# A change to a kernel

A Trainium2 kernel in raw Bass. Each change is traced through the code before it is run; then its result is given, and at the end why.

## The inputs

The reference program's inputs, by name, type and shape:

~~~text
x: float32 [8, 128, 256]
fside_S2_0: float32 [128]
ctx_2048: float32 [8, 128, 256]
L0_attn_Wq: float32 [256, 256]
L0_attn_Wk: float32 [256, 64]
L0_attn_Wv: float32 [256, 64]
L0_attn_Wo: float32 [256, 256]
L0_xattn_k: float32 [16, 256]
L0_ffn_w1: float32 [1024, 256]
L0_ffn_w2: float32 [1024, 256]
L0_ffn_w3: float32 [256, 1024]
~~~

## The kernel

This version passes the check below. Parts that the changes do not touch are left out, as marked.

~~~python
import concourse.bass as bass
import concourse.mybir as mybir
from contextlib import ExitStack
F32 = mybir.dt.float32
BF16 = mybir.dt.bfloat16
F16 = mybir.dt.float16
I8 = mybir.dt.int8
ALU = mybir.AluOpType
ACT = mybir.ActivationFunctionType
AX = mybir.AxisListType
P = 128
B = 8
C = 256
CK = C // P
NH, NKV, HD = 16, 4, 16
GRP = NH // NKV
QKW = (NH + NKV) * HD
QKVW = QKW + NKV * HD
PARTS = 6
AUG = 6
STK = PARTS * HD + AUG
VP = 3
VA = HD + 1
NV = 5
NRING = 4
G, NI = 16, 8
U = 4
FF = 1024
FK = FF // P
QG = 64
QB = 127.0
LN_EPS = 1e-5
Q_EPS = 1e-5
EXP_LIFT, X_LIFT, H_LIFT = 7, 11, 8
T_COS, T_SIN, T_ID, T_MASK, T_AUG, T_SEL = 0, QKW, 2 * QKW, 2 * QKW + P, 2 * QKW + 2 * P, 2 * QKW + 2 * P + (NH + NKV) * AUG
T_END = T_SEL + NH
def at_step(stage, b, *which):
    if 0 <= b < B:
        stage(b, *which)
STATS_GROUPS = (slice(0, 1), slice(1, 2), slice(2, 4), slice(4, B))
def stats_group(b):
    return [n for n, seqs in enumerate(STATS_GROUPS) if seqs.start <= b < seqs.stop][0]
def decoder_layer(nc, x, ctx_t, skip, filt, wqkv, wo, w1t, w2t, w3t, table, out):
    with ExitStack() as stack:
        def sb(name, shape, dt=F32):
            return stack.enter_context(nc.sbuf_tensor(name, shape, dt))
        sems = {}
        def sem(name):
            if name not in sems:
                sems[name] = stack.enter_context(nc.semaphore(name))
            return sems[name]
# ... lines 52 to 67 left out
        raw = sb("raw", [P, 2, QKVW])
        rot_a = sb("rot_a", [P, QKW])
        rot_b = sb("rot_b", [P, QKW])
        rot = sb("rot", [P, 2, QKW])
        rest = sb("rest", [P, 2, QKW])
        qk = [sb(f"qk{i}", [P, NH + NKV, STK], BF16) for i in range(2)]
        vrest = sb("vrest", [P, 2, NKV, HD])
        vaug = sb("vaug", [P, NV, NKV, VP, VA], BF16)
        qT = sb("qT", [P, 2, NH, P], BF16)
        kT = sb("kT", [P, 2, NKV, P], BF16)
        nmax = sb("nmax", [P, 2, NH])
        nm_parts = sb("nm_parts", [P, 2, P], BF16)
        nmT = sb("nmT", [P, 2, P], BF16)
        pT = sb("pT", [P, NH, P])
        pTh = sb("pTh", [P, 2, NH, P], F16)
        pTl = sb("pTl", [P, 2, NH, P], F16)
        osum = sb("osum", [P, 2, NH, VA])
        rl = sb("rl", [P, 2, NH])
        at = sb("at", [P, 2, C])
        atT = sb("atT", [P, 2, CK, P])
# ... lines 88 to 109 left out
        NX, NF = C // QG, FF // QG
# ... lines 111 to 126 left out
        xq = rest[:, :, 0:C]
        xhi = sb("xhi", [P, 2, CK, P], F16)
        xlo = sb("xlo", [P, 2, CK, P], F16)
        gate = pT[:, :, :].rearrange("p (u h) t -> p u (h t)", u=2)
        hid = pTh[:, :, :, :].rearrange("p u h t -> p (u h t)").bitcast(F32).rearrange("p (u f) -> p u f", u=2)
        hq = kv[:, :, :, :, :, :].rearrange("p u k b i j -> p u (k b i j)")
        ham = sb("ham", [P, 2, NF])
        hrc = sb("hrc", [P, 2, NF])
# ... lines 135 to 146 left out
        ident = tab[:, T_ID:T_ID + P]
        ring = stack.enter_context(nc.psum_tensor("ring", [P, NRING, 512], F32))
        pq = stack.enter_context(nc.psum_tensor("pq", [P, 2 * 512], BF16))
        pt = stack.enter_context(nc.psum_tensor("pt", [P, 512], F32))
        pproj = stack.enter_context(nc.psum_tensor("pproj", [P, 512], F32))
        pacc = stack.enter_context(nc.psum_tensor("pacc", [P, 512], F32))
        pt_bf = pt[:, :].bitcast(BF16)
        block = stack.enter_context(nc.Block())
        def split(t, n):
            return t.rearrange("p (g e) -> p g e", g=n)
        def repeat(t):
            return t[:, :].rearrange("p (o k) -> p o k", o=1).broadcast_to([P, GRP, P])
        def conv_bank(b):
            return ring[:, b, :] if b < NRING else pt
        def hidden_banks(b):
            return (ring[:, 0, :], ring[:, 1, :]) if b == B - 1 else (pq[:, :].bitcast(F32), pproj[:, :])
        def down_bank(b):
            return pt if b == B - 2 else pacc
        def over(t, n):
            return t.rearrange("p (g o) -> p g o", o=1).broadcast_to([P, t.shape[1], n])
        @block.sync
        def _(sp):
# ... lines 169 to 180 left out
            with sp.Fori(1, G // U) as n:
                for u in range(U):
                    sp.wait_ge(sem("conv_done"), n * (CK * U) + CK * (u + 1 - U))
                    src = filt[bass.ds(n * U + u, 1), :, :].rearrange("o p c -> (o p) c")
                    sp.dma_start(toep[:, u, :], src).then_inc(sem(f"toep_in{u}"), 16)
            for b in range(B):
                sp.wait_ge(sem("out_ready"), b + 1)
# ... lines 188 to 191 left out
        def _(pe):
            mm, tr = nc.tensor.matmul, nc.tensor.transpose
            def t_x(b):
                u = b % 2
                pe.wait_ge(sem("xn_ready"), b + 1)
                if b >= 1:
                    pe.wait_ge(sem("raw_ready"), b)
                if b >= 5:
                    pe.wait_ge(sem("osum_ready"), 2 * (b - 4))
                for k in range(CK):
                    last = tr(pproj[:, k * P:(k + 1) * P], xn[:, u, k * P:(k + 1) * P], ident)
                last.then_inc(sem("xnT_ps"), 1)
            owner = []
            def pt_owner(name, value):
                owner[:] = [(name, value)]
            def pt_free(e):
                for name, value in owner:
                    e.wait_ge(sem(name), value)
            def qkv(b):
                u = b % 2
                pe.wait_ge(sem("xnT_ready"), b + 1)
                if b == 0:
                    pe.wait_ge(sem("wqkv_in"), 16)
                for k in range(CK):
                    last = mm(pproj[:, 0:QKVW], xnT[:, u, k, :], wqkv_s[:, k, :], start=(k == 0), stop=(k == CK - 1))
                last.then_inc(sem("qkv_ps"), 1)
            def t_q(b, r):
                u = b % 2
# ... lines 220 to 228 left out
            def t_k(b):
                u = b % 2
                pt_free(pe)
                for g in range(NKV):
                    last = tr(pt_bf[0:STK, g * P:(g + 1) * P], qk[u][:, NH + g, :], ident_bf[:, :])
                last.then_inc(sem("kT_ps"), 1)
                pt_owner("kT_ready", b + 1)
# ... lines 236 to 242 left out
                    pe.wait_ge(sem("exp_done"), 2 * (b - 1) + r + 1)
# ... lines 244 to 251 left out
            def t_m(b):
                u = b % 2
                pe.wait_ge(sem("nm_ready"), 2 * (b + 1))
                pt_free(pe)
                tr(pt_bf[:, 0:P], nm_parts[:, u, :], ident_bf[:, :]).then_inc(sem("nmT_ps"), 1)
                pt_owner("nmT_ready", b + 1)
            def scores_t(b, r):
# ... lines 259 to 262 left out
                for j in range(2):
# ... lines 264 to 267 left out
                    for i in range(GRP):
                        last = mm(bank[:, i * P:(i + 1) * P], sel_bf[:, g * GRP + i, :], nmT[:, u, :],
                                  start=False, stop=(i == GRP - 1))
                last.then_inc(sem("scoresT_ps"), 1)
            def values(b, r):
                u = b % 2
                if r == 0:
                    pe.wait_ge(sem("vhi_ready"), b + 1)
                    pe.wait_ge(sem("vmid_ready"), b + 1)
                    pe.wait_ge(sem("vlow_ready"), b + 1)
                    if b >= 1:
                        pe.wait_ge(sem("x2_ready"), b)
                else:
                    pe.wait_ge(sem("raw_ready"), min(b + 5, B))
                if b == B - 1 and r == 1:
                    pe.wait_ge(sem("last_pl_ready"), 1)
                else:
                    pe.wait_ge(sem("pl_ready"), 2 * b + r + 1)
                bank = (pacc, pproj)[r]
                for i in range(8):
                    h = 8 * r + i
                    for part in (pTh, pTl):
                        last = mm(bank[:, i * VP * VA:(i + 1) * VP * VA], part[:, u, h, :],
                                  vaug[:, b % NV, h // GRP, :, :].rearrange("p c d -> p (c d)"),
                                  start=(part is pTh), stop=(part is pTl))
                last.then_inc(sem("values_ps"), 1)
            def t_a(b):
                u = b % 2
                pe.wait_ge(sem("at_ready"), b + 1)
                for k in range(CK):
                    last = tr(pacc[:, k * P:(k + 1) * P], at[:, u, k * P:(k + 1) * P], ident)
                last.then_inc(sem("atT_ps"), 1)
            def project(b):
                u = b % 2
                pe.wait_ge(sem("atT_ready"), b + 1)
                if b == 0:
                    pe.wait_ge(sem("wo_in"), 16)
                for k in range(CK):
                    last = mm(pacc[:, 0:C], atT[:, u, k, :], wo_s[:, k, :], start=(k == 0), stop=(k == CK - 1))
                last.then_inc(sem("proj_ps"), 1)
            def t_v(b):
                u = b % 2
                pe.wait_ge(sem("vn_ready"), b + 1)
                pt_free(pe)
                for k in range(CK):
                    last = tr(pt[:, k * P:(k + 1) * P], vn[:, u, k * P:(k + 1) * P], ident)
                last.then_inc(sem("vT_ps"), 1)
                pt_owner("vT_ready", b + 1)
            pe.wait_ge(sem("table_in"), 16)
# ... lines 317 to 338 left out
            for s in range(1, B + 2):
# ... lines 340 to 343 left out
                    at_step(t_v, s - 3)
                at_step(qkv, s + 3)
                at_step(t_m, s)
                at_step(values, s - 1, 0)
                at_step(scores_t, s, 0)
                at_step(t_q, s + 1, 0)
                at_step(t_k, s + 1)
                at_step(values, s - 1, 1)
                if s == B:
                    t_v(B - 2)
                at_step(scores_t, s, 1)
# ... lines 355 to 358 left out
            t_v(B - 1)
            pe.wait_ge(sem("exp_done"), 2 * B)
            def conv(n, u, later):
                pe.wait_ge(sem(f"toep_in{u}"), n * 16 + 16)
# ... lines 363 to 375 left out
            pe.wait_ge(sem("x2_ready"), B)
# ... lines 377 to 396 left out
            def t_xq(b):
                u = b % 2
                pe.wait_ge(sem("xq_ready"), b + 1)
                if b == 0:
                    pe.wait_ge(sem("vT_ready"), B)
                pt_free(pe)
                for k in range(CK):
                    last = mm(pt[:, k * P:(k + 1) * P], xq[:, u, k * P:(k + 1) * P], ident, is_transpose=True,
                              start=(k == 0), stop=(k == CK - 1))
                last.then_inc(sem("xqT_ps"), 1)
            def less_xhi(b):
                u = b % 2
                pe.wait_ge(sem("xhi_ready"), b + 1)
                mm(pt[:, 0:C], neg_ident_bf[:, :], xhi[:, u, :, :].rearrange("p k t -> p (k t)"), start=False, stop=True,
                   skip_group_check=True)\
                    .then_inc(sem("xlo_ps"), 1)
                pt_owner("xlo_ready", b + 1)
# ... lines 414 to 439 left out
                    pe.wait_ge(sem("raw_ready"), B)
# ... lines 441 to 446 left out
            def less_hhi(b):
                u = b % 2
                for j in range(2):
                    pe.wait_ge(sem("hhi_ready"), 2 * b + j + 1)
                    mm(hidden_banks(b)[j], neg_ident_bf[:, :], hhi[:, u, 4 * j:4 * j + 4, :].rearrange("p k t -> p (k t)"),
                       start=False, stop=True, skip_group_check=True).then_inc(sem("hlo_ps"), 1)
# ... lines 453 to 482 left out
        def _(act):
            copy = nc.scalar.copy
            act.dma_start(tab[:, :], table).then_inc(sem("table_in"), 16)
            def e_x(b):
                u = b % 2
                act.wait_ge(sem("xnT_ps"), b + 1)
                if b >= 2:
                    act.wait_ge(sem("qkv_ps"), b - 1)
                copy(xnT[:, u, :, :].rearrange("p k t -> p (k t)"), pproj[:, 0:C]).then_inc(sem("xnT_ready"), 1)
            def e_qkv(b):
                u = b % 2
                act.wait_ge(sem("qkv_ps"), b + 1)
                if b >= 2:
                    act.wait_ge(sem("rot_ready"), b - 1)
                    act.wait_ge(sem("vrest_ready"), b - 1)
                copy(raw[:, u, :], pproj[:, 0:QKVW]).then_inc(sem("raw_ready"), 1)
            def v_hi(b):
                act.wait_ge(sem("raw_ready"), b + 1)
                if b == 0:
                    act.wait_ge(sem("vaug_ones"), 2)
                if b >= NV:
                    act.wait_ge(sem("values_ps"), 2 * (b - NV + 1))
                copy(vaug[:, b % NV, :, 0, 0:HD], split(raw[:, b % 2, QKW:QKVW], NKV)).then_inc(sem("vhi_ready"), 1)
            def v_mid(b):
                act.wait_ge(sem("vrest_ready"), b + 1)
                copy(vaug[:, b % NV, :, 1, 0:HD], vrest[:, b % 2, :, :]).then_inc(sem("vmid_ready"), 1)
            def hi_parts(b):
                u = b % 2
                act.wait_ge(sem("rot_ready"), b + 1)
                if b == 0:
                    act.wait_ge(sem("aug_ready"), 2)
                if b >= 2:
                    act.wait_ge(sem("kT_ps"), b - 1)
                    act.wait_ge(sem("qT_ps"), 2 * (b - 1))
                q = split(rot[:, u, 0:NH * HD], NH)
                k = split(rot[:, u, NH * HD:QKW], NKV)
                dst = qk[u][:, 0:NH, 0:3 * HD].rearrange("p h (s d) -> p h s d", s=3)
                copy(dst, q.rearrange("p h (o d) -> p h o d", o=1).broadcast_to([P, NH, 3, HD])).then_inc(sem("hi_ready"), 1)
                kd = qk[u][:, NH:NH + NKV, :]
                copy(kd[:, :, 0:HD], k).then_inc(sem("hi_ready"), 1)
                copy(kd[:, :, 3 * HD:4 * HD], k).then_inc(sem("k_hi_ready"), 1)
                copy(kd[:, :, 5 * HD:6 * HD], k).then_inc(sem("k_hi_ready"), 1)
            def mids(b):
                u = b % 2
                act.wait_ge(sem("rest_ready"), b + 1)
                q = split(rest[:, u, 0:NH * HD], NH)
                k = split(rest[:, u, NH * HD:QKW], NKV)
                dst = qk[u][:, 0:NH, 3 * HD:5 * HD].rearrange("p h (s d) -> p h s d", s=2)
                copy(dst, q.rearrange("p h (o d) -> p h o d", o=1).broadcast_to([P, NH, 2, HD]))\
                    .then_inc(sem("mid_ready"), 1)
                kd = qk[u][:, NH:NH + NKV, :]
                copy(kd[:, :, HD:2 * HD], k).then_inc(sem("mid_ready"), 1)
                copy(kd[:, :, 4 * HD:5 * HD], k).then_inc(sem("k_mid_ready"), 1)
            def e_k(b):
                u = b % 2
                act.wait_ge(sem("kT_ps"), b + 1)
                if b >= 2:
                    act.wait_ge(sem("scoresT_ps"), 2 * (b - 1))
                copy(kT[0:STK, u, :, :].rearrange("p g t -> p (g t)"), pt_bf[0:STK, 0:NKV * P]).then_inc(sem("kT_ready"), 1)
            def e_m(b):
                u = b % 2
                act.wait_ge(sem("nmT_ps"), b + 1)
                if b >= 2:
                    act.wait_ge(sem("scoresT_ps"), 2 * (b - 1))
                copy(nmT[:, u, :], pt_bf[:, 0:P]).then_inc(sem("nmT_ready"), 1)
            def exps(b, r):
                u = b % 2
                act.wait_ge(sem("scoresT_ps"), 2 * b + r + 1)
                if b >= 2:
                    act.wait_ge(sem("values_ps"), 2 * (b - 2) + r + 1)
                src = ring[:, 2 * r:2 * r + 2, :].rearrange("p g t -> p (g t)")
                nc.scalar.activation(pTh[:, u, 8 * r:8 * r + 8, :].rearrange("p h t -> p (h t)"), src, ACT.Exp)\
                    .then_inc(sem("ph_ready"), 1)
                if b >= 1:
                    act.wait_ge(sem("pl_ready"), 2 * (b - 1) + r + 1)
                nc.scalar.activation(pT[:, 8 * r:8 * r + 8, :].rearrange("p h t -> p (h t)"), src, ACT.Exp)\
                    .then_inc(sem("exp_done"), 1)
            def e_a(b):
                u = b % 2
                act.wait_ge(sem("atT_ps"), b + 1)
                if b >= 2:
                    act.wait_ge(sem("proj_ps"), b - 1)
                copy(atT[:, u, :, :].rearrange("p k t -> p (k t)"), pacc[:, 0:C]).then_inc(sem("atT_ready"), 1)
            def e_v(b):
                act.wait_ge(sem("vT_ps"), b + 1)
                copy(vT[:, :, b, :], pt[:, 0:C].rearrange("p (k t) -> p k t", k=CK)).then_inc(sem("vT_ready"), 1)
            e_x(0)
            e_qkv(0)
            v_hi(0)
            e_x(1)
            hi_parts(0)
            mids(0)
            e_qkv(1)
            v_hi(1)
            v_mid(0)
            e_k(0)
            e_x(2)
            hi_parts(1)
            mids(1)
            v_mid(1)
            e_qkv(2)
            e_m(0)
            v_hi(2)
            exps(0, 0)
            e_k(1)
            exps(0, 1)
            e_x(3)
            v_mid(2)
            hi_parts(2)
            e_qkv(3)
            v_hi(3)
            for s in range(1, B + 2):
                at_step(e_x, s + 3)
                at_step(mids, s + 1)
                at_step(hi_parts, s + 2)
                if s <= B:
                    at_step(e_v, s - 3)
                if s == B:
                    e_v(B - 2)
                at_step(e_m, s)
                at_step(e_qkv, s + 3)
                at_step(v_hi, s + 3)
                at_step(exps, s, 0)
                at_step(e_k, s + 1)
                if s == B - 1:
                    e_a(s - 1)
                at_step(exps, s, 1)
                if s != B - 1:
                    at_step(e_a, s - 1)
                at_step(v_mid, s + 2)
            e_v(B - 1)
            for n, (name, src, dst) in enumerate((("w1_in", w1f, w1s), ("w2_in", w2f, w2s), ("w3_in", w3f, w3s))):
                act.wait_ge(sem(name), 16)
# ... lines 616 to 620 left out
            def e_xq(b):
                u = b % 2
                act.wait_ge(sem("xqT_ps"), b + 1)
                if b >= 2:
                    act.wait_ge(sem("up_ps"), b - 1)
                copy(xhi[:, u, :, :].rearrange("p k t -> p (k t)"), pt[:, 0:C]).then_inc(sem("xhi_ready"), 1)
            def silu(b):
                u = b % 2
                act.wait_ge(sem("gate_ps"), b + 1)
                if b == 0:
                    act.wait_ge(sem("sw_ready"), 2)
                if b >= 2:
                    act.wait_ge(sem("hid_ready"), b - 1)
                nc.scalar.activation(gate[:, u, :], ring[:, 0:2, :].rearrange("p g t -> p (g t)"), ACT.Silu,
                                     scale=sw[:, 0:1]).then_inc(sem("gate_ready"), 1)
            def round_h(b):
                u = b % 2
                act.wait_ge(sem("hscaled"), b + 1)
                if b >= 2:
                    act.wait_ge(sem("hq_ready"), b - 1)
                copy(hi8[:, u, :], hv[:, u, :]).then_inc(sem("hround_ready"), 1)
            def e_h(b, j):
                u = b % 2
                act.wait_ge(sem("hT_ps"), 2 * b + j + 1)
                if b >= 2:
                    act.wait_ge(sem("down_ps"), b - 1)
                src = hidden_banks(b)[j]
                copy(hhi[:, u, 4 * j:4 * j + 4, :].rearrange("p k t -> p (k t)"), src).then_inc(sem("hhi_ready"), 1)
            def low_x(b):
                u = b % 2
                act.wait_ge(sem("xlo_ps"), b + 1)
                copy(xlo[:, u, :, :].rearrange("p k t -> p (k t)"), pt[:, 0:C]).then_inc(sem("xlo_ready"), 1)
            def low_h(b, j):
                u = b % 2
                act.wait_ge(sem("hlo_ps"), 2 * b + j + 1)
                src = hidden_banks(b)[j]
                copy(hlo[:, u, 4 * j:4 * j + 4, :].rearrange("p k t -> p (k t)"), src).then_inc(sem("hlo_ready"), 1)
            def norm3(b):
                u = b % 2
                act.wait_ge(sem("nb3_ready"), b + 1)
                if b >= 2:
                    act.wait_ge(sem("xq_ready"), b - 1)
                nc.scalar.activation(x3n[:, u, :], xs[:, b, :], ACT.Identity, bias=nb3[:, u:u + 1], scale=rs3[:, u:u + 1])\
                    .then_inc(sem("x3n_ready"), 1)
# ... lines 665 to 681 left out
        def _(v):
            V = nc.vector
            tt, ts = V.tensor_tensor, V.tensor_scalar
            def wait(name, value):
                v.wait_ge(sem(name), value)
            def stats1(b):
                wait(f"x_in{min(b, 2)}", 16)
                V.bn_stats(st1[:, b, :], xs[:, b, :]).then_inc(sem("st1_ready"), 1)
                wait("st1_ready", b + 1)
                V.bn_aggr(mv1[:, b, :], st1[:, b, :]).then_inc(sem("mv1_ready"), 1)
                wait("mv1_ready", b + 1)
                ts(ve1[:, b:b + 1], mv1[:, b, 1:2], LN_EPS, None, ALU.add).then_inc(sem("ve1_ready"), 1)
# ... lines 694 to 703 left out
            def norm1(b):
                u = b % 2
                wait("rs1_ready", stats_group(b) + 1)
                if b >= 2:
                    wait("xnT_ps", b - 1)
                ts(xn[:, u, :], xs[:, b, :], mv1[:, b, 0:1], rs1[:, b:b + 1], ALU.subtract, ALU.mult)\
                    .then_inc(sem("xn_ready"), 1)
            def first_cosines():
                wait("raw_ready", 1)
                tt(rot_a[:, :], raw[:, 0, 0:QKW], tab[:, T_COS:T_COS + QKW], ALU.mult).then_inc(sem("first_cos"), 1)
# ... lines 714 to 724 left out
            def rests(b):
                u = b % 2
                wait("hi_ready", 2 * (b + 1))
                tt(split(rest[:, u, :], NH + NKV), split(rot[:, u, :], NH + NKV), qk[u][:, :, 0:HD], ALU.subtract)\
                    .then_inc(sem("rest_ready"), 1)
            def lows(b):
                u = b % 2
                wait("mid_ready", 2 * (b + 1))
                r = split(rest[:, u, :], NH + NKV)
                tt(qk[u][:, 0:NH, 5 * HD:6 * HD], r[:, 0:NH, :], qk[u][:, 0:NH, 3 * HD:4 * HD], ALU.subtract)\
                    .then_inc(sem("low_ready"), 1)
                tt(qk[u][:, NH:NH + NKV, 2 * HD:3 * HD], r[:, NH:NH + NKV, :], qk[u][:, NH:NH + NKV, HD:2 * HD],
                   ALU.subtract).then_inc(sem("low_ready"), 1)
            def e_q(b, r):
                u = b % 2
                wait("qT_ps", 2 * b + r + 1)
                if b >= 2:
                    wait("scoresT_ps", 2 * (b - 1))
                V.tensor_copy(qT[0:STK, u, 8 * r:8 * r + 8, :].rearrange("p h t -> p (h t)"), pq[0:STK, :])\
                    .then_inc(sem(f"qT_ready{r}"), 1)
            def maxima(b, r):
# ... lines 746 to 749 left out
                V.tensor_reduce(nmax[:, u, 8 * r:8 * r + 8],
                                ring[:, 2 * r:2 * r + 2, :].rearrange("p g (i k) -> p (g i) k", i=GRP),
                                AX.X, ALU.max, negate=True).then_inc(sem("max_done"), 1)
                if r == 0:
                    return
# ... lines 755 to 759 left out
                V.tensor_copy(nm_parts[:, u, 0:NH], nmax[:, u, :]).then_inc(sem("nm_ready"), 1)
                wait("nm_ready", 2 * b + 1)
                tt(nm_parts[:, u, NH:2 * NH], nmax[:, u, :], nm_parts[:, u, 0:NH], ALU.subtract).then_inc(sem("nm_ready"), 1)
            def last_p_low():
                wait("exp_done", 2 * B)
                wait("values_ps", 2 * (B - 3) + 2)
                tt(pTl[:, (B - 1) % 2, 8:NH, :], pT[:, 8:NH, :], pTh[:, (B - 1) % 2, 8:NH, :], ALU.subtract)\
                    .then_inc(sem("last_pl_ready"), 1)
            def sum_values(b, r):
                u = b % 2
                wait("values_ps", 2 * b + r + 1)
                V.tensor_reduce(osum[:, u, 8 * r:8 * r + 8, :],
                                (pacc, pproj)[r][:, 0:8 * VP * VA].rearrange("p (h c d) -> p h d c", h=8, c=VP),
                                AX.X, ALU.add).then_inc(sem("osum_ready"), 1)
            def normalise(b):
                u = b % 2
                wait("osum_ready", 2 * (b + 1))
                V.reciprocal(rl[:, u, :], osum[:, u, :, HD]).then_inc(sem("rl_ready"), 1)
                wait("rl_ready", b + 1)
                if b >= 2:
                    wait("atT_ps", b - 1)
                tt(split(at[:, u, :], NH), osum[:, u, :, 0:HD], over(rl[:, u, :], HD), ALU.mult).then_inc(sem("at_ready"), 1)
            def residual2(b):
                u = b % 2
                wait("proj_ps", b + 1)
                tt(xs[:, b, :], pacc[:, 0:C], xs[:, b, :], ALU.add).then_inc(sem("x2_ready"), 1)
                wait("x2_ready", b + 1)
                V.bn_stats(st2[:, u, :], xs[:, b, :]).then_inc(sem("st2_ready"), 1)
                wait("st2_ready", b + 1)
                V.bn_aggr(mv2[:, u, :], st2[:, u, :]).then_inc(sem("mv2_ready"), 1)
                wait("mv2_ready", b + 1)
                ts(ve2[:, u:u + 1], mv2[:, u, 1:2], LN_EPS, None, ALU.add).then_inc(sem("ve2_ready"), 1)
            def norm2(b):
                u = b % 2
                wait("rs2_ready", b + 1)
                if b >= 2:
                    wait("vT_ps", b - 1)
                ts(vn[:, u, :], xs[:, b, :], mv2[:, u, 0:1], rs2[:, u:u + 1], ALU.subtract, ALU.mult)\
                    .then_inc(sem("vn_ready"), 1)
# ... lines 799 to 834 left out
            for s in range(1, B + 2):
                if s > 1:
                    at_step(maxima, s, 1)
                at_step(residual2, s - 2)
                if s == B:
                    last_p_low()
                at_step(lows, s + 1)
                at_step(norm1, s + 5)
                at_step(sum_values, s - 1, 0)
                at_step(rests, s + 2)
                at_step(rope, s + 3)
                if s == B:
                    norm2(B - 2)
                at_step(sum_values, s - 1, 1)
                at_step(e_q, s + 1, 0)
                at_step(normalise, s - 1)
                if s != B:
# ... lines 852 to 854 left out
            def skip_sums(seqs):
                wait("skv_ready", seqs.stop)
                for k in range(CK):
                    V.tensor_reduce(wsk[:, k, seqs, :], skc[:, k, seqs, :].rearrange("p b (g i) -> p b g i", i=NI),
                                    AX.X, ALU.add).then_inc(sem("wsk_ready"), 1)
            skip_sums(slice(0, B - 1))
            skip_sums(slice(B - 1, B))
# ... lines 862 to 891 left out
            def scales_x(b):
                u = b % 2
                wait("x3n_ready", b + 1)
                if b >= 2:
                    wait("xq_ready", b - 1)
                scales(xam, xrc, xsc, x3n, NX, "x", b, Q_EPS)
                wait("x_rc", b + 1)
                tt(split(xv[:, u, :], NX), split(x3n[:, u, :], NX), over(xrc[:, u, :], QG), ALU.mult)\
                    .then_inc(sem("xscaled"), 1)
            def scales(am, rc, sc, src, groups, name, b, eps):
                u = b % 2
                V.tensor_reduce(am[:, u, :], split(src[:, u, :], groups), AX.X, ALU.max, apply_absolute_value=True)\
                    .then_inc(sem(name + "_amax"), 1)
                wait(name + "_amax", b + 1)
                ts(sc[:, u, :], am[:, u, :], eps, 1.0 / QB, ALU.max, ALU.mult).then_inc(sem(name + "_sc"), 1)
                wait(name + "_sc", b + 1)
                V.reciprocal(rc[:, u, :], sc[:, u, :]).then_inc(sem(name + "_rc"), 1)
# ... lines 909 to 921 left out
            def dequant_x(b):
                u = b % 2
                wait("xscaled", b + 1)
                wait("xsc_up_ready", b + 1)
                if b >= 2:
                    wait("xqT_ps", b - 1)
                V.scalar_tensor_tensor(split(xq[:, u, :], NX), split(xv[:, u, :], NX), -QB, over(xsc_up[:, u, :], QG),
                                       ALU.max, ALU.mult).then_inc(sem("xq_ready"), 1)
            def scale_last():
                u = (B - 1) % 2
                wait("h_rc", B)
                tt(split(hi8[:, u, :], NF), split(hid[:, u, :], NF), over(hrc[:, u, :], QG), ALU.mult)\
                    .then_inc(sem("last_round"), 1)
# ... lines 935 to 945 left out
            def result(b):
                u = b % 2
                wait("down_ps", b + 1)
                wait("hout_ready", b + 1)
                if b >= 2:
                    wait(f"out_stored{u}", 16 * (b // 2))
                V.scalar_tensor_tensor(res[:, u, :], down_bank(b)[:, 0:C], hout[:, b:b + 1], xs[:, b, :], ALU.mult, ALU.add)\
                    .then_inc(sem("out_ready"), 1)
# ... lines 954 to 977 left out
        def _(gp):
            Q = nc.gpsimd
# ... lines 980 to 982 left out
            Q.memset(zero[:, :], 0.0).then_inc(sem("eps_ready"), 1)
            Q.memset(x_lift[:, :], 2.0 ** X_LIFT).then_inc(sem("eps_ready"), 1)
            Q.memset(h_lift[:, :], 2.0 ** H_LIFT).then_inc(sem("eps_ready"), 1)
            Q.memset(mean_ones[:, :], 1.0 / (C * FF)).then_inc(sem("ones_ready"), 1)
            Q.memset(vaug[:, :, :, :, :], 0.0).then_inc(sem("vaug_ones"), 1)
            gp.wait_ge(sem("vaug_ones"), 1)
            Q.memset(vaug[:, :, :, 0, HD:VA], 1.0).then_inc(sem("vaug_ones"), 1)
            gp.wait_ge(sem("half_ready"), 1)
            def rsqrt1(n):
                gp.wait_ge(sem("ve1_ready"), n + 1)
                which = STATS_GROUPS[n]
                Q.tensor_tensor(rs1[:, which], ve1[:, which], half_neg[:, which], ALU.pow).then_inc(sem("rs1_ready"), 1)
            def v_rest(b):
                gp.wait_ge(sem("vhi_ready"), b + 1)
                if b >= 2:
                    gp.wait_ge(sem("vlow_ready"), b - 1)
                Q.tensor_tensor(vrest[:, b % 2, :, :], split(raw[:, b % 2, QKW:QKVW], NKV), vaug[:, b % NV, :, 0, 0:HD],
                                ALU.subtract).then_inc(sem("vrest_ready"), 1)
            def v_low(b):
                gp.wait_ge(sem("vmid_ready"), b + 1)
                Q.tensor_tensor(vaug[:, b % NV, :, 2, 0:HD], vrest[:, b % 2, :, :], vaug[:, b % NV, :, 1, 0:HD],
                                ALU.subtract).then_inc(sem("vlow_ready"), 1)
            def p_low(b, r):
                u = b % 2
                gp.wait_ge(sem("exp_done"), 2 * b + r + 1)
                if b >= 2:
                    gp.wait_ge(sem("values_ps"), 2 * (b - 2) + r + 1)
                heads = slice(8 * r, 8 * r + 8)
                Q.tensor_tensor(pTl[:, u, heads, :], pT[:, heads, :], pTh[:, u, heads, :], ALU.subtract)\
                    .then_inc(sem("pl_ready"), 1)
            def terms(b):
                u = b % 2
                gp.wait_ge(sem("raw_ready"), b + 1)
                if b == 0:
                    gp.wait_ge(sem("table_in"), 16)
                if b >= 1:
                    gp.wait_ge(sem("rot_ready"), b)
                    Q.tensor_tensor(rot_a[:, :], raw[:, u, 0:QKW], tab[:, T_COS:T_COS + QKW], ALU.mult)\
                        .then_inc(sem("cos_terms"), 1)
                rv = raw[:, u, 0:QKW].rearrange("p (h s d) -> p h s d", s=2, d=HD // 2)
                tv = tab[:, T_SIN:T_SIN + QKW].rearrange("p (h s d) -> p h s d", s=2, d=HD // 2)
                ov = rot_b[:, :].rearrange("p (h s d) -> p h s d", s=2, d=HD // 2)
                for s in range(2):
                    Q.tensor_tensor(ov[:, :, s, :], rv[:, :, 1 - s, :], tv[:, :, s, :], ALU.mult)\
                        .then_inc(sem("sin_terms"), 1)
            def skip_sum(b):
                if b == 0:
                    gp.wait_ge(sem("ctx_in"), 16)
                    gp.wait_ge(sem("skip_in"), 16)
                Q.tensor_tensor(skc[:, :, b, :], cT[:, :, b, :],
                                skip_b[:, :].rearrange("p (o d) -> p o d", o=1).broadcast_to([P, CK, P]),
                                ALU.mult).then_inc(sem("skc_ready"), 1)
                gp.wait_ge(sem("vT_ready"), b + 1)
                gp.wait_ge(sem("skc_ready"), b + 1)
                Q.tensor_tensor(skc[:, :, b, :], skc[:, :, b, :], vT[:, :, b, :], ALU.mult).then_inc(sem("skv_ready"), 1)
            def rsqrt2(b):
                u = b % 2
                gp.wait_ge(sem("ve2_ready"), b + 1)
                if b >= 2:
                    gp.wait_ge(sem("vn_ready"), b - 1)
                Q.tensor_tensor(rs2[:, u:u + 1], ve2[:, u:u + 1], half_neg[:, 0:1], ALU.pow).then_inc(sem("rs2_ready"), 1)
            rsqrt1(0)
            rsqrt1(1)
            terms(0)
            v_rest(0)
            rsqrt1(2)
            terms(1)
            v_rest(1)
            v_low(0)
            v_low(1)
            terms(2)
            v_rest(2)
            rsqrt1(3)
            p_low(0, 0)
            p_low(0, 1)
            terms(3)
            v_rest(3)
            for s in range(1, B + 1):
                at_step(v_low, s + 1)
                at_step(terms, s + 3)
                at_step(v_rest, s + 3)
                at_step(skip_sum, s - 3)
                at_step(rsqrt2, s - 2)
                at_step(p_low, s, 0)
                if s < B - 1:
                    at_step(p_low, s, 1)
            def products(n, u, k, seqs, name):
                ch = bass.ds(n * (U * NI) + u * NI, NI)
                shape = [P, seqs.stop - seqs.start, NI, NI]
                vi = vT[:, k, seqs, ch].rearrange("p b (i o) -> p b i o", o=1).broadcast_to(shape)
                cj = cT[:, k, seqs, ch].rearrange("p b (o j) -> p b o j", o=1).broadcast_to(shape)
                Q.tensor_tensor(kv[:, u % 2, k, seqs, :, :], vi, cj, ALU.mult).then_inc(sem(name), 1)
            def group_products(n, u):
                gp.wait_ge(sem("conv_done"), n * (CK * U) + CK * (u - 1))
                for k in range(CK):
                    products(n, u, k, slice(0, B), "kv_ready")
            def skip_share(n, u):
                ch = bass.ds(n * (U * NI) + u * NI, NI)
                for k in range(CK):
                    Q.tensor_tensor(skc[:, k, :, ch], cT[:, k, :, ch],
                                    wsk[:, k, :, bass.ds(n * U + u, 1)].broadcast_to([P, B, NI]), ALU.mult)\
                        .then_inc(sem("skip_ready"), 1)
# ... lines 1085 to 1117 left out
            def scale_h(b):
                u = b % 2
                gp.wait_ge(sem("h_rc"), b + 1)
                if b >= 2:
                    gp.wait_ge(sem("hround_ready"), b - 1)
                Q.tensor_tensor(split(hv[:, u, :], NF), split(hid[:, u, :], NF), over(hrc[:, u, :], QG), ALU.mult)\
                    .then_inc(sem("hscaled"), 1)
            def lift_x(b):
                u = b % 2
                gp.wait_ge(sem("x_sc"), b + 1)
                if b >= 2:
                    gp.wait_ge(sem("xq_ready"), b - 1)
                Q.tensor_tensor(xsc_up[:, u, :], xsc[:, u, :], x_lift[:, :].broadcast_to([P, NX]), ALU.mult)\
                    .then_inc(sem("xsc_up_ready"), 1)
# ... lines 1132 to 1154 left out
def _tables(np):
# ... lines 1156 to 1169 left out
    def parts(a):
        out, rest = [], a.astype(np.float32)
        for _ in range(3):
            bits = rest.view(np.uint32)
            hi = ((bits + np.uint32(0x7FFF) + ((bits >> np.uint32(16)) & np.uint32(1))) & np.uint32(0xFFFF0000)).view(np.float32)
            out.append(hi)
            rest = (rest - hi).astype(np.float32)
        return out
# ... lines 1178 to 1186 left out
    t[:, T_AUG:T_AUG + (NH + NKV) * AUG] = aug.reshape(P, -1)
    for r in range(2 * NH):
        t[r, T_SEL + r % NH] = 1.0
    t[2 * NH, T_SEL:T_SEL + NH] = EXP_LIFT
    return t
def kernel(x, fside_S2_0, ctx_2048, L0_attn_Wq, L0_attn_Wk, L0_attn_Wv, L0_attn_Wo, L0_xattn_k,
           L0_ffn_w1, L0_ffn_w2, L0_ffn_w3):
    import numpy as np
    import concourse.bacc as bacc
    from concourse.bass_utils import run_bass_kernel_spmd
    arrays = {
        "x": np.ascontiguousarray(x),
        "ctx_t": np.ascontiguousarray(np.transpose(ctx_2048, (2, 0, 1)).reshape(C, B * P)),
        "skip": np.ascontiguousarray(fside_S2_0),
        "filt": np.ascontiguousarray(np.lib.stride_tricks.sliding_window_view(
            np.pad(np.asarray(L0_xattn_k), ((0, 0), (P - 1, 0))), C, axis=1)[:, ::-1]),
        "wqkv": np.ascontiguousarray(np.concatenate([L0_attn_Wq, L0_attn_Wk, L0_attn_Wv], axis=1)),
        "wo": np.ascontiguousarray(L0_attn_Wo),
        "w1t": np.ascontiguousarray(np.transpose(L0_ffn_w1)),
        "w2t": np.ascontiguousarray(np.transpose(L0_ffn_w2)),
        "w3t": np.ascontiguousarray(np.transpose(L0_ffn_w3)),
        "table": _tables(np),
    }
    nc = bacc.Bacc("TRN2", target_bir_lowering=False, num_devices=1)
    aps = {n: nc.dram_tensor(n, a.shape, F32, kind="ExternalInput").ap() for n, a in arrays.items()}
    out = nc.dram_tensor("out", (B, P, C), F32, kind="ExternalOutput").ap()
    decoder_layer(nc, out=out, **aps)
    r = run_bass_kernel_spmd(nc, [arrays], core_ids=[0])
    return r.results[0]["out"]
~~~

## The check

Each version is built for the chip and then run in the instruction-level simulator with its race detector on. The run must end, and the outputs must be finite and agree with the reference within bounds. A version can fail by a data race, a semaphore race, a deadlock, NaN or inf, wrong values, a read of memory that it has not written, or a refusal by the build. The simulator fills memory that was never written with NaN and refuses most reads of bytes that still belong to an earlier tile.

## Change 1, to the kernel above

~~~diff
--- before.py
+++ after.py
@@ -19,8 +19,7 @@
 PARTS = 6
 AUG = 6
 STK = PARTS * HD + AUG
-VP = 3
-VA = HD + 1
+VC = 32
 NV = 5
 NRING = 4
 G, NI = 16, 8
@@ -31,7 +30,7 @@
 QB = 127.0
 LN_EPS = 1e-5
 Q_EPS = 1e-5
-EXP_LIFT, X_LIFT, H_LIFT = 7, 11, 8
+X_LIFT, H_LIFT = 11, 8
 T_COS, T_SIN, T_ID, T_MASK, T_AUG, T_SEL = 0, QKW, 2 * QKW, 2 * QKW + P, 2 * QKW + 2 * P, 2 * QKW + 2 * P + (NH + NKV) * AUG
 T_END = T_SEL + NH
 def at_step(stage, b, *which):
@@ -71,17 +70,14 @@
         rot = sb("rot", [P, 2, QKW])
         rest = sb("rest", [P, 2, QKW])
         qk = [sb(f"qk{i}", [P, NH + NKV, STK], BF16) for i in range(2)]
-        vrest = sb("vrest", [P, 2, NKV, HD])
-        vaug = sb("vaug", [P, NV, NKV, VP, VA], BF16)
+        vaug = sb("vaug", [P, NV, NKV, VC])
         qT = sb("qT", [P, 2, NH, P], BF16)
         kT = sb("kT", [P, 2, NKV, P], BF16)
         nmax = sb("nmax", [P, 2, NH])
         nm_parts = sb("nm_parts", [P, 2, P], BF16)
         nmT = sb("nmT", [P, 2, P], BF16)
-        pT = sb("pT", [P, NH, P])
-        pTh = sb("pTh", [P, 2, NH, P], F16)
-        pTl = sb("pTl", [P, 2, NH, P], F16)
-        osum = sb("osum", [P, 2, NH, VA])
+        pT = sb("pT", [P, 2, NH, P])
+        pv = sb("pv", [P, 2, GRP, P])
         rl = sb("rl", [P, 2, NH])
         at = sb("at", [P, 2, C])
         atT = sb("atT", [P, 2, CK, P])
@@ -127,8 +123,8 @@
         xq = rest[:, :, 0:C]
         xhi = sb("xhi", [P, 2, CK, P], F16)
         xlo = sb("xlo", [P, 2, CK, P], F16)
-        gate = pT[:, :, :].rearrange("p (u h) t -> p u (h t)", u=2)
-        hid = pTh[:, :, :, :].rearrange("p u h t -> p (u h t)").bitcast(F32).rearrange("p (u f) -> p u f", u=2)
+        gate = pT[:, 0, :, :].rearrange("p (u h) t -> p u (h t)", u=2)
+        hid = pT[:, 1, :, :].rearrange("p (u h) t -> p u (h t)", u=2)
         hq = kv[:, :, :, :, :, :].rearrange("p u k b i j -> p u (k b i j)")
         ham = sb("ham", [P, 2, NF])
         hrc = sb("hrc", [P, 2, NF])
@@ -197,7 +193,7 @@
                 if b >= 1:
                     pe.wait_ge(sem("raw_ready"), b)
                 if b >= 5:
-                    pe.wait_ge(sem("osum_ready"), 2 * (b - 4))
+                    pe.wait_ge(sem("at_ready"), b - 4)
                 for k in range(CK):
                     last = tr(pproj[:, k * P:(k + 1) * P], xn[:, u, k * P:(k + 1) * P], ident)
                 last.then_inc(sem("xnT_ps"), 1)
@@ -269,28 +265,23 @@
                         last = mm(bank[:, i * P:(i + 1) * P], sel_bf[:, g * GRP + i, :], nmT[:, u, :],
                                   start=False, stop=(i == GRP - 1))
                 last.then_inc(sem("scoresT_ps"), 1)
-            def values(b, r):
-                u = b % 2
-                if r == 0:
-                    pe.wait_ge(sem("vhi_ready"), b + 1)
-                    pe.wait_ge(sem("vmid_ready"), b + 1)
-                    pe.wait_ge(sem("vlow_ready"), b + 1)
-                    if b >= 1:
-                        pe.wait_ge(sem("x2_ready"), b)
-                else:
-                    pe.wait_ge(sem("raw_ready"), min(b + 5, B))
-                if b == B - 1 and r == 1:
-                    pe.wait_ge(sem("last_pl_ready"), 1)
-                else:
-                    pe.wait_ge(sem("pl_ready"), 2 * b + r + 1)
-                bank = (pacc, pproj)[r]
-                for i in range(8):
-                    h = 8 * r + i
-                    for part in (pTh, pTl):
-                        last = mm(bank[:, i * VP * VA:(i + 1) * VP * VA], part[:, u, h, :],
-                                  vaug[:, b % NV, h // GRP, :, :].rearrange("p c d -> p (c d)"),
-                                  start=(part is pTh), stop=(part is pTl))
+            def values(b):
+                u = b % 2
+                pe.wait_ge(sem("vaug_ready"), b + 1)
+                if b >= 1:
+                    pe.wait_ge(sem("x2_ready"), b)
+                pe.wait_ge(sem("exp_done"), 2 * (b + 1))
+                for g in range(NKV):
+                    last = mm(pacc[g * VC:(g + 1) * VC, :], vaug[:, b % NV, g, :],
+                              pT[:, u, g * GRP:(g + 1) * GRP, :].rearrange("p i t -> p (i t)"), start=True, stop=True,
+                              tile_position=(0, g * VC))
                 last.then_inc(sem("values_ps"), 1)
+            def t_p(b):
+                pe.wait_ge(sem("pv_ready"), b + 1)
+                pe.wait_ge(sem("raw_ready"), min(b + 5, B))
+                for i in range(GRP):
+                    last = tr(pproj[:, i * P:(i + 1) * P], pv[:, b % 2, i, :], ident)
+                last.then_inc(sem("pvT_ps"), 1)
             def t_a(b):
                 u = b % 2
                 pe.wait_ge(sem("at_ready"), b + 1)
@@ -344,11 +335,11 @@
                     at_step(t_v, s - 3)
                 at_step(qkv, s + 3)
                 at_step(t_m, s)
-                at_step(values, s - 1, 0)
+                at_step(values, s - 1)
                 at_step(scores_t, s, 0)
                 at_step(t_q, s + 1, 0)
                 at_step(t_k, s + 1)
-                at_step(values, s - 1, 1)
+                at_step(t_p, s - 1)
                 if s == B:
                     t_v(B - 2)
                 at_step(scores_t, s, 1)
@@ -494,18 +485,8 @@
                 act.wait_ge(sem("qkv_ps"), b + 1)
                 if b >= 2:
                     act.wait_ge(sem("rot_ready"), b - 1)
-                    act.wait_ge(sem("vrest_ready"), b - 1)
+                    act.wait_ge(sem("vaug_ready"), b - 1)
                 copy(raw[:, u, :], pproj[:, 0:QKVW]).then_inc(sem("raw_ready"), 1)
-            def v_hi(b):
-                act.wait_ge(sem("raw_ready"), b + 1)
-                if b == 0:
-                    act.wait_ge(sem("vaug_ones"), 2)
-                if b >= NV:
-                    act.wait_ge(sem("values_ps"), 2 * (b - NV + 1))
-                copy(vaug[:, b % NV, :, 0, 0:HD], split(raw[:, b % 2, QKW:QKVW], NKV)).then_inc(sem("vhi_ready"), 1)
-            def v_mid(b):
-                act.wait_ge(sem("vrest_ready"), b + 1)
-                copy(vaug[:, b % NV, :, 1, 0:HD], vrest[:, b % 2, :, :]).then_inc(sem("vmid_ready"), 1)
             def hi_parts(b):
                 u = b % 2
                 act.wait_ge(sem("rot_ready"), b + 1)
@@ -549,14 +530,15 @@
                 u = b % 2
                 act.wait_ge(sem("scoresT_ps"), 2 * b + r + 1)
                 if b >= 2:
-                    act.wait_ge(sem("values_ps"), 2 * (b - 2) + r + 1)
+                    act.wait_ge(sem("values_ps"), b - 1)
                 src = ring[:, 2 * r:2 * r + 2, :].rearrange("p g t -> p (g t)")
-                nc.scalar.activation(pTh[:, u, 8 * r:8 * r + 8, :].rearrange("p h t -> p (h t)"), src, ACT.Exp)\
-                    .then_inc(sem("ph_ready"), 1)
-                if b >= 1:
-                    act.wait_ge(sem("pl_ready"), 2 * (b - 1) + r + 1)
-                nc.scalar.activation(pT[:, 8 * r:8 * r + 8, :].rearrange("p h t -> p (h t)"), src, ACT.Exp)\
+                nc.scalar.activation(pT[:, u, 8 * r:8 * r + 8, :].rearrange("p h t -> p (h t)"), src, ACT.Exp)\
                     .then_inc(sem("exp_done"), 1)
+            def e_pv(b):
+                act.wait_ge(sem("values_ps"), b + 1)
+                if b >= 2:
+                    act.wait_ge(sem("pvT_ps"), b - 1)
+                copy(pv[:, b % 2, :, :].rearrange("p i t -> p (i t)"), pacc[:, :]).then_inc(sem("pv_ready"), 1)
             def e_a(b):
                 u = b % 2
                 act.wait_ge(sem("atT_ps"), b + 1)
@@ -568,29 +550,22 @@
                 copy(vT[:, :, b, :], pt[:, 0:C].rearrange("p (k t) -> p k t", k=CK)).then_inc(sem("vT_ready"), 1)
             e_x(0)
             e_qkv(0)
-            v_hi(0)
             e_x(1)
             hi_parts(0)
             mids(0)
             e_qkv(1)
-            v_hi(1)
-            v_mid(0)
             e_k(0)
             e_x(2)
             hi_parts(1)
             mids(1)
-            v_mid(1)
             e_qkv(2)
             e_m(0)
-            v_hi(2)
             exps(0, 0)
             e_k(1)
             exps(0, 1)
             e_x(3)
-            v_mid(2)
             hi_parts(2)
             e_qkv(3)
-            v_hi(3)
             for s in range(1, B + 2):
                 at_step(e_x, s + 3)
                 at_step(mids, s + 1)
@@ -601,7 +576,7 @@
                     e_v(B - 2)
                 at_step(e_m, s)
                 at_step(e_qkv, s + 3)
-                at_step(v_hi, s + 3)
+                at_step(e_pv, s - 1)
                 at_step(exps, s, 0)
                 at_step(e_k, s + 1)
                 if s == B - 1:
@@ -609,7 +584,6 @@
                 at_step(exps, s, 1)
                 if s != B - 1:
                     at_step(e_a, s - 1)
-                at_step(v_mid, s + 2)
             e_v(B - 1)
             for n, (name, src, dst) in enumerate((("w1_in", w1f, w1s), ("w2_in", w2f, w2s), ("w3_in", w3f, w3s))):
                 act.wait_ge(sem(name), 16)
@@ -760,25 +734,18 @@
                 V.tensor_copy(nm_parts[:, u, 0:NH], nmax[:, u, :]).then_inc(sem("nm_ready"), 1)
                 wait("nm_ready", 2 * b + 1)
                 tt(nm_parts[:, u, NH:2 * NH], nmax[:, u, :], nm_parts[:, u, 0:NH], ALU.subtract).then_inc(sem("nm_ready"), 1)
-            def last_p_low():
-                wait("exp_done", 2 * B)
-                wait("values_ps", 2 * (B - 3) + 2)
-                tt(pTl[:, (B - 1) % 2, 8:NH, :], pT[:, 8:NH, :], pTh[:, (B - 1) % 2, 8:NH, :], ALU.subtract)\
-                    .then_inc(sem("last_pl_ready"), 1)
-            def sum_values(b, r):
-                u = b % 2
-                wait("values_ps", 2 * b + r + 1)
-                V.tensor_reduce(osum[:, u, 8 * r:8 * r + 8, :],
-                                (pacc, pproj)[r][:, 0:8 * VP * VA].rearrange("p (h c d) -> p h d c", h=8, c=VP),
-                                AX.X, ALU.add).then_inc(sem("osum_ready"), 1)
             def normalise(b):
                 u = b % 2
-                wait("osum_ready", 2 * (b + 1))
-                V.reciprocal(rl[:, u, :], osum[:, u, :, HD]).then_inc(sem("rl_ready"), 1)
+                wait("pvT_ps", b + 1)
+                parts = pproj[:, :].rearrange("p (i g c) -> p i g c", i=GRP, g=NKV)
+                rlv = rl[:, u, :].rearrange("p (i g) -> p i g", i=GRP)
+                V.reciprocal(rlv, parts[:, :, :, HD]).then_inc(sem("rl_ready"), 1)
                 wait("rl_ready", b + 1)
                 if b >= 2:
                     wait("atT_ps", b - 1)
-                tt(split(at[:, u, :], NH), osum[:, u, :, 0:HD], over(rl[:, u, :], HD), ALU.mult).then_inc(sem("at_ready"), 1)
+                tt(at[:, u, :].rearrange("p (g i d) -> p i g d", g=NKV, i=GRP), parts[:, :, :, 0:HD],
+                   rl[:, u, :].rearrange("p (i g o) -> p i g o", i=GRP, o=1).broadcast_to([P, GRP, NKV, HD]), ALU.mult)\
+                    .then_inc(sem("at_ready"), 1)
             def residual2(b):
                 u = b % 2
                 wait("proj_ps", b + 1)
@@ -836,16 +803,12 @@
                 if s > 1:
                     at_step(maxima, s, 1)
                 at_step(residual2, s - 2)
-                if s == B:
-                    last_p_low()
                 at_step(lows, s + 1)
                 at_step(norm1, s + 5)
-                at_step(sum_values, s - 1, 0)
                 at_step(rests, s + 2)
                 at_step(rope, s + 3)
                 if s == B:
                     norm2(B - 2)
-                at_step(sum_values, s - 1, 1)
                 at_step(e_q, s + 1, 0)
                 at_step(normalise, s - 1)
                 if s != B:
@@ -984,32 +947,21 @@
             Q.memset(x_lift[:, :], 2.0 ** X_LIFT).then_inc(sem("eps_ready"), 1)
             Q.memset(h_lift[:, :], 2.0 ** H_LIFT).then_inc(sem("eps_ready"), 1)
             Q.memset(mean_ones[:, :], 1.0 / (C * FF)).then_inc(sem("ones_ready"), 1)
-            Q.memset(vaug[:, :, :, :, :], 0.0).then_inc(sem("vaug_ones"), 1)
+            Q.memset(vaug[:, :, :, :], 0.0).then_inc(sem("vaug_ones"), 1)
             gp.wait_ge(sem("vaug_ones"), 1)
-            Q.memset(vaug[:, :, :, 0, HD:VA], 1.0).then_inc(sem("vaug_ones"), 1)
+            Q.memset(vaug[:, :, :, HD:HD + 1], 1.0).then_inc(sem("vaug_ones"), 1)
             gp.wait_ge(sem("half_ready"), 1)
             def rsqrt1(n):
                 gp.wait_ge(sem("ve1_ready"), n + 1)
                 which = STATS_GROUPS[n]
                 Q.tensor_tensor(rs1[:, which], ve1[:, which], half_neg[:, which], ALU.pow).then_inc(sem("rs1_ready"), 1)
-            def v_rest(b):
-                gp.wait_ge(sem("vhi_ready"), b + 1)
-                if b >= 2:
-                    gp.wait_ge(sem("vlow_ready"), b - 1)
-                Q.tensor_tensor(vrest[:, b % 2, :, :], split(raw[:, b % 2, QKW:QKVW], NKV), vaug[:, b % NV, :, 0, 0:HD],
-                                ALU.subtract).then_inc(sem("vrest_ready"), 1)
-            def v_low(b):
-                gp.wait_ge(sem("vmid_ready"), b + 1)
-                Q.tensor_tensor(vaug[:, b % NV, :, 2, 0:HD], vrest[:, b % 2, :, :], vaug[:, b % NV, :, 1, 0:HD],
-                                ALU.subtract).then_inc(sem("vlow_ready"), 1)
-            def p_low(b, r):
-                u = b % 2
-                gp.wait_ge(sem("exp_done"), 2 * b + r + 1)
-                if b >= 2:
-                    gp.wait_ge(sem("values_ps"), 2 * (b - 2) + r + 1)
-                heads = slice(8 * r, 8 * r + 8)
-                Q.tensor_tensor(pTl[:, u, heads, :], pT[:, heads, :], pTh[:, u, heads, :], ALU.subtract)\
-                    .then_inc(sem("pl_ready"), 1)
+            def v_copy(b):
+                gp.wait_ge(sem("raw_ready"), b + 1)
+                if b == 0:
+                    gp.wait_ge(sem("vaug_ones"), 2)
+                if b >= NV:
+                    gp.wait_ge(sem("values_ps"), b - NV + 1)
+                Q.tensor_copy(vaug[:, b % NV, :, 0:HD], split(raw[:, b % 2, QKW:QKVW], NKV)).then_inc(sem("vaug_ready"), 1)
             def terms(b):
                 u = b % 2
                 gp.wait_ge(sem("raw_ready"), b + 1)
@@ -1044,28 +996,20 @@
             rsqrt1(0)
             rsqrt1(1)
             terms(0)
-            v_rest(0)
+            v_copy(0)
             rsqrt1(2)
             terms(1)
-            v_rest(1)
-            v_low(0)
-            v_low(1)
+            v_copy(1)
             terms(2)
-            v_rest(2)
+            v_copy(2)
             rsqrt1(3)
-            p_low(0, 0)
-            p_low(0, 1)
             terms(3)
-            v_rest(3)
+            v_copy(3)
             for s in range(1, B + 1):
-                at_step(v_low, s + 1)
                 at_step(terms, s + 3)
-                at_step(v_rest, s + 3)
+                at_step(v_copy, s + 3)
                 at_step(skip_sum, s - 3)
                 at_step(rsqrt2, s - 2)
-                at_step(p_low, s, 0)
-                if s < B - 1:
-                    at_step(p_low, s, 1)
             def products(n, u, k, seqs, name):
                 ch = bass.ds(n * (U * NI) + u * NI, NI)
                 shape = [P, seqs.stop - seqs.start, NI, NI]
@@ -1187,7 +1131,6 @@
     t[:, T_AUG:T_AUG + (NH + NKV) * AUG] = aug.reshape(P, -1)
     for r in range(2 * NH):
         t[r, T_SEL + r % NH] = 1.0
-    t[2 * NH, T_SEL:T_SEL + NH] = EXP_LIFT
     return t
 def kernel(x, fside_S2_0, ctx_2048, L0_attn_Wq, L0_attn_Wk, L0_attn_Wv, L0_attn_Wo, L0_xattn_k,
            L0_ffn_w1, L0_ffn_w2, L0_ffn_w3):
~~~

### Trace

1. Hunks, in order.
 - Constants: `VP`, `VA` and `EXP_LIFT` go; `VC = 32` comes.
 - Buffers: `vaug` becomes fp32 `[P, NV, NKV, 32]`; `pT` becomes `[P, 2, NH, P]` fp32; `pv` is new; `pTh`, `pTl`, `osum`, `vrest` go.
 - `gate` and `hid` move to `pT[:, 0]` and `pT[:, 1]`.
 - `t_x` waits on `at_ready` instead of `osum_ready`.
 - PE: `values(b)` is one stage into `pacc` in four column tiles; new `t_p(b)` transposes `pv` into `pproj` (`pvT_ps`). In the loop, `values(s-1)` takes the first old place and `t_p(s-1)` the second.
 - ACT: `v_hi` and `v_mid` go; `exps` writes once; new `e_pv` goes after `e_qkv`.
 - DVE: `last_p_low` and `sum_values` go; `normalise` reads `pproj`.
 - Pool: `v_rest`, `v_low`, `p_low` go; `v_copy` comes (`vaug_ready`).
 - Table: the lift row of the selector goes.

2. Space and shapes. `pT`, `pTh`, `pTl` took 8 KiB each per partition; now `pT` takes 16 KiB and `pv` 4 KiB, so this part shrinks. `gate` is `pT[:, 0]` of 16·128 = 2048 values, split as 2 × 1024 = FF; `hid` is the same.

3. The `values` operands. Stationary `vaug[:, b % NV, g, :]` is 128 × 32, moving `pT` is 128 × 512, and the output is `pacc[32g:32g+32, :]`, one 2 KiB bank. The Trainium skill's PSUM page says a first matmul clears bits over the bank and the quadrants it writes; the four outputs lie in four quadrants, so no group clears another. The tensor engine page ties the column tile to the output's start partition; `(0, g * VC)` gives 0, 32, 64, 96, which matches.

4. Does anything unwritten reach `values`? `Q.memset(vaug[:, :, :, :], 0.0)` fills all 32 columns, column 16 becomes 1.0, and `v_copy(0)` waits for `vaug_ones` 2. Columns 17 to 31 are zero. `pT` halves are covered by `exp_done` 2(b+1). Closed.

5. Layout. `pv` rows are g·32+c and its blocks are i·128+t. After `t_p`, `pproj` column i·128+g·32+c matches `"p (i g c)"`. Head h = g·4+i, and `at` is viewed as `(g i d)`. The product takes one PSUM input (`parts`) and one SBUF input (`rl`), legal for the Vector engine. Without the lift the exponent loses a factor common to numerator and denominator, so the quotient keeps its value.

6. Ring reuse. `v_copy(5)` overwrites slot 0 after `values_ps` 1, that is `values(0)`. `exps(2)` overwrites `pT` slot 0 after `values_ps` 1. `e_pv(2)` overwrites `pv` slot 0 after `pvT_ps` 1, that is `t_p(0)`. `e_qkv(2)` overwrites `raw` slot 0 after `vaug_ready` 1 and `rot_ready` 1. All four counts fit.

7. Can `pproj` be overwritten before `normalise` has read it? `t_x(5)` waits for `at_ready` 1, which is `normalise(0)`. For `t_p(4)` there is no later `t_x`; but `values(4)` waits for `x2_ready` 4, `residual2(3)` waits for `proj_ps` 4, and that follows `at_ready` 4. Closed. The read by `e_qkv(b+4)` is closed by `raw_ready` min(b+5, B) in `t_p`.

8. `pacc`: `t_a(b)` waits for `at_ready` b+1, which follows `pvT_ps` and hence `pv_ready` b+1, so `e_pv` has finished reading. `values(b+1)` waits for `x2_ready` b+1.

9. Queue orders, step s = 1. ACT: `e_x(4)`, `mids(2)`, `hi_parts(3)`, `e_m(1)`, `e_qkv(4)`, `e_pv(0)`, `exps(1, 0)`, `e_k(2)`, `exps(1, 1)`, `e_a(0)`. PE: `qkv(4)`, `t_m(1)`, `values(0)`, `scores_t(1, 0)`, `t_q(2, 0)`, `t_k(2)`, `t_p(0)`, `scores_t(1, 1)`. `values(0)` needs `exp_done` 2 from the prologue; `e_pv(0)` needs `values_ps` 1; `t_p(0)` needs `pv_ready` 1. ACT requires nothing from PE before `e_pv(0)` that stands after `t_p(0)`. This step advances.

10. Middle step s = 4. ACT has `e_v(1)` early, waiting for `vT_ps` 2. PE has `at_step(t_v, s - 3)`, that is `t_v(1)`, ahead of `qkv(7)` and of `t_p(3)`. `e_pv(3)` follows `e_v(1)`, so there is no inversion. Step 7 is similar: `e_v(4)` pairs with a `t_v(4)` ahead of `values(6)`; `e_a(6)` after `exps(7, 0)` depends on `e_pv(6)`, which stands earlier.

11. Step s = B = 8. ACT issues `e_v(5)`, then by `if s == B:` it issues `e_v(B - 2)` = `e_v(6)`, and only after that comes `at_step(e_pv, s - 1)` = `e_pv(7)`. `e_v(6)` waits for `vT_ps` ≥ 7.
 On PE in that step: `t_v(5)`, `values(7)`, `t_p(7)`, then `if s == B: t_v(B - 2)` = `t_v(6)`. Each `t_v` gives one increment; `t_v(0)` to `t_v(5)` give six, so the seventh must come from `t_v(6)`.
 `t_p(7)` stands before it and begins with `pe.wait_ge(sem("pv_ready"), b + 1)`, that is `pv_ready` ≥ 8, whose eighth increment comes from `e_pv(7)`.

12. Is that a closed cycle? `e_pv(7)` is behind `e_v(6)` on ACT; `e_v(6)` needs `t_v(6)`; `t_v(6)` is behind `t_p(7)` on PE; `t_p(7)` needs `e_pv(7)`. Waits are taken in order on each engine's stream, and no timing alters it. Could another producer serve either semaphore? `pv_ready` is raised only in `e_pv`, a new name. `vT_ps` is raised in `t_v`; the printed calls put index 6 only after `t_p(7)`. The left-out lines 340 to 343 stand over the `t_v` call for s − 3, which is index 5 here.

13. Why did the old order advance at s = 8? In the same place stood `values(7, 1)`, which waited for `last_pl_ready`, raised by DVE from `exp_done` 16, which ACT had finished in step 7. It asked nothing of ACT after `e_v(6)`. The new `t_p` does.

14. Remaining places. Pool: `v_copy(s+3)` asks only for `raw_ready` and old `values_ps`. DVE at s = 8 puts `norm2(6)` ahead of `normalise(7)`, so `vn_ready` 7 is not the obstacle; `normalise(7)` then starves on `pvT_ps` 8. Later, `hid` overwrites `pT[:, 1]` only in the FFN phase, past the stall. Hidden lines (scores, conv, t_o and others) are left out and decide nothing here.

15. Weighing. Steps 2 to 10 close; the cycle of steps 11 and 12 holds on every schedule and is met at s = 8, with no earlier race found. The forecast is that ACT and PE wait on each other for ever.

Verdict before the run: it deadlocks (chance of passing: 3 in 100).

### Result

The version deadlocked.

~~~text
DeadlockException: Deadlock detected!
simulate(): machine quiescent with 12 timeline(s) still parked — deadlock:
  Core 0: PE waits for ACT, ACT waits for PE.
  The program has branches, so an instruction said to be still to come may never run.
  Core 0: PE is stuck at I-1011 (EventSemaphore, just before kernel.py:283): pv_ready (Sem142) is 7 and must be >= 8. ACT I-1913 (TensorCopy, kernel.py:541) would add 1, but comes 2 instructions after I-1910, where ACT is stuck.
  Core 0: ACT is stuck at I-1910 (TensorCopy, kernel.py:550): vT_ps (Sem150) is 6 and must be >= 7. PE I-1019 (Matmult, kernel.py:304) would add 1, but comes 7 instructions after I-1011, where PE is stuck; 1 more instruction would add to it.
  Core 0: SP is stuck at I-3486 (FusedRegOps, just before kernel.py:181): conv_done (Sem114) is 0 and must be >= 2. PE I-1034 (Matmult, kernel.py:359) would add 1, b
~~~

## Trying a fix

Steps 11 and 12 found it: PE is stuck in `t_p(7)` with `pv_ready` 7 of 8, ACT in `e_v(6)` with `vT_ps` 6 of 7. The cut SP line, `conv_done` 0, follows. A repair must issue `e_pv(7)` before `e_v(6)`, matching PE's order.

~~~diff
--- before.py
+++ after.py
@@ -573,9 +573,9 @@
                 if s <= B:
                     at_step(e_v, s - 3)
-                if s == B:
-                    e_v(B - 2)
                 at_step(e_m, s)
                 at_step(e_qkv, s + 3)
                 at_step(e_pv, s - 1)
+                if s == B:
+                    e_v(B - 2)
                 at_step(exps, s, 0)
                 at_step(e_k, s + 1)
~~~

At s = 8 ACT now issues `e_v(5)`, `e_pv(7)`, `e_v(6)`, and PE issues `t_v(5)`, `values(7)`, `t_p(7)`, `t_v(6)`. `values(7)` needs `x2_ready` 7, which does not depend on `e_v(6)`, so both queues advance. `e_m(8)` and `e_qkv(11)` are empty, and no count or buffer changes. The remaining risk is the tail and the FFN phase, never reached before, where left-out lines reuse `pT` and the banks; the printed waits cover them. Chance of passing: 87 in 100.

The patched version passed the check.

The pass confirms that issuing `e_pv(7)` before `e_v(6)` cures the cycle, in the simulator; the patched version was not run on a chip. "A repair must issue `e_pv(7)` before `e_v(6)`" is false: by the printed lines, moving `t_v(B - 2)` above `t_p` would also serve. The forecast's "printed waits cover them" reaches into left-out lines.

## Why change 1 failed

Each engine takes its waits in program order, as the message's placing of the missing increments shows. Before the change, `values(7, 1)` in the place of `t_p` needed nothing from ACT behind `e_v(6)`. A chip would hang too (not run): the Trainium skill's hang page names unsatisfiable semaphore waits as a cause.

The trace in hindsight. Steps 11 and 12 decided it and hold: they place the two calls on each engine and count the six earlier increments of `vT_ps`. Step 13 rightly names what protected the older order.

Steps 9, 10 and 11 rest partly on left-out lines, for the place of `t_x` and `t_a` and for what stands over the early `t_v`. The result bears out that the sixth `t_v` had been issued before the stall. The pass of the patched version supports the closures of steps 2 to 8 in the simulator only; no second fault showed.

To carry over. When a producer such as `e_pv` is inserted into an unrolled schedule, run the steps by hand on every engine involved, the special last step included, and check that no call ahead of it, conditional or not, waits for something that another engine issues only after consuming its result.
